# A change to a kernel

A Trainium2 kernel in raw Bass. Each change is traced through the code before it is run; then its result is given, and at the end why.

## The inputs

From the reference program:

~~~python
kernel_name = 'mk_prb_d1_jaxref_r8_b76f73'
~~~

The reference program's inputs, by name, type and shape:

~~~text
L0_attn_u: float32 [4, 512, 128]
L0_attn_W_in: float32 [128, 812]
L0_attn_W_out: float32 [256, 128]
L0_attn_dt_bias: float32 [4]
L0_attn_B_bias: float32 [4, 128]
L0_attn_C_bias: float32 [4, 128]
L0_attn_B_norm_w: float32 [128]
L0_attn_C_norm_w: float32 [128]
L0_attn_D: float32 [4]
L0_ffn_Wr: float32 [128, 16]
L0_ffn_br: float32 [16]
L0_ffn_W1: float32 [16, 128, 512]
L0_ffn_W3: float32 [16, 128, 512]
L0_ffn_W2: float32 [16, 512, 128]
L0_ffn_gamma: float32 [16, 128]
L0_ffn_beta: float32 [16, 128]
~~~

## The kernel

This version passes the check below. Parts that the changes do not touch are left out, as marked.

~~~python
import concourse.bass as bass
from concourse import mybir
from contextlib import ExitStack
def build(nc, A_u, A_Win, A_Wout, A_dtb, A_Bb, A_Cb, A_Bw, A_Cw, A_D, A_Wr, A_br, A_W1, A_W3, A_W2,
          A_gamma, A_beta, A_out):
    fp32, bf16, fp16, i32 = mybir.dt.float32, mybir.dt.bfloat16, mybir.dt.float16, mybir.dt.int32
    ALU = mybir.AluOpType
    ACT = mybir.ActivationFunctionType
    X = mybir.AxisListType.X
    P = 128
    NBATCH, SEQ, DM = A_u.shape
    NT = NBATCH * SEQ // P
    TB = SEQ // P
    T = NT * P
    NH, DS = A_Bb.shape
    DI = A_Wout.shape[0]
    HD = DI // NH
    NA = (A_Win.shape[1] - 2 * DI - 2 * DS - 3 * NH)
    NE, _, F = A_W1.shape
# ... lines 20 to 22 left out
    ZX, BC = 2 * DI, 2 * DS
    NARROW = 3 * NH + NA + NE
    WIDE = ZX + BC
    H = P // 2
    HALVES = (TOPK * T - NE) // H + NE
    NFULL = TOPK * T // P
    NMIX = NE // 2
    assert HALVES - 2 * NFULL <= 2 * NMIX
    NB = NFULL + NMIX
    NU = NFULL + 2 * NMIX
# ... lines 33 to 35 left out
    HALF = 3
    SLOTS = 2 * HALF
    FIVE, MIXED = 5, 2
    assert T <= 2048 and NA == 32
    assert NB == FIVE * NMIX and 2 * NB == FIVE * NT
    PRE = 10880
    WARM = 6
# ... lines 43 to 49 stand in the diff
    HALF_PI = 1.5707963267948966
    TINY = 1e-37
# ... lines 52 to 57 stand in the diff
        def sb(name, shape, dt=fp32):
            return ctx.enter_context(nc.sbuf_tensor(name, shape, dt))
        def sem(name):
            return ctx.enter_context(nc.semaphore(name))
        def sems(name, n):
            return [sem(f"{name}{j}") for j in range(n)]
        bank = [ctx.enter_context(nc.psum_tensor(f"bank{i}", [P, 512], fp32)) for i in range(8)]
# ... lines 65 to 67 left out
        w_in = sb("w_in", [P, WIDE + NARROW])
        w_out = sb("w_out", [P, 2, DM])
        bias_kq = sb("bias_kq", [P, 2, NH, DS])
        nw_kq = sb("nw_kq", [P, 2, DS])
        br = sb("br", [P, NE])
        dtb = sb("dtb", [P, NH])
        dskip = sb("dskip", [P, NH])
        ident = sb("ident", [P, P])
        iota_e = sb("iota_e", [P, NE])
        mhalf = sb("mhalf", [P, NT])
        half_pi = sb("half_pi", [P, 1])
        acc = sb("acc", [P, NT, DM])
        xnT = sb("xnT", [P, T])
# ... lines 81 to 83 left out
        eL = sb("eL", [P, 3, NT, NH])
        own = sb("own", [P, NT, NH])
        lnw = sb("lnw", [P, NT, NH])
        wstate = sb("wstate", [P, NT, NH])
        wtop = sb("wtop", [P, TOPK, NT])
        blk_e = sb("blk_e", [1, NU], i32)
# ... lines 90 to 92 left out
        rms = sb("rms", [P, 2])
        kq = sb("kq", [P, 2, NH, DS])
# ... lines 95 to 97 left out
        flat_rot = rot[:, :, :, :, :].rearrange("p r q h n -> p (r q h n)")
        kqT = sb("kqT", [P, 2, NH * P])
# ... lines 100 to 111 stand in the diff
        rows_end = xrow[:, :, :].rearrange("p t c -> p (t c)")
        gl = rows_end[:, 0:F]
# ... lines 114 to 118 left out
        mv = sb("mv", [P, 2])
        rstd = sb("rstd", [P, 1])
# ... lines 121 to 127 stand in the diff
        def scratch(shape, dt=fp32):
            n = 1
            for s in shape[1:]:
                n *= s
            flat = pre[:, :]
            words = n if dt not in (bf16, fp16) else (n + 1) // 2
            v = flat[:, used[0]:used[0] + words]
            used[0] += words
            if dt != fp32:
                v = v.bitcast(dt)
            if len(shape) == 3:
                v = v.rearrange("p (a b) -> p a b", b=shape[2])
            if len(shape) == 4:
                v = v.rearrange("p (a b c) -> p a b c", b=shape[2], c=shape[3])
            return v
# ... lines 143 to 146 left out
        tri_h = scratch([P, P], bf16)
        ones_h = scratch([P, P], bf16)
# ... lines 149 to 151 left out
        dump = scratch([P, NB])
        val_h = scratch([P, NQ], fp16)
# ... lines 154 to 159 stand in the diff
        negm = scratch([P, NT])
        rx = scratch([P, NT])
# ... lines 162 to 188 left out
        comb = scratch([P, NT, NE])
# ... lines 190 to 198 left out
        base = scratch([P, NE])
        zer = scratch([P, NE])
        at_full, at_mix, full_n, mix_n, behind = (scratch([P, 1]) for _ in range(5))
# ... lines 202 to 215 left out
        cut_ = kq[:, :, :, :].rearrange("p q h n -> p (q h n)")[:, 0:TB * NH * NA]
        combT = sb("combT", [NE, 4, TB * P])
        assert used[0] <= PRE, used[0]
# ... lines 219 to 233 stand in the diff
            "dtp_ready"))
        pos_used, gidx_ready, sidx_ready, blk_e_ready = (sem(n) for n in (
# ... lines 236 to 248 stand in the diff
        f = {n: sem("f_" + n) for n in fnames.split()}
        blk_in, gam_in, res_out = sems("f_blk_in", SLOTS), sems("f_gam_in", SLOTS), sems("f_res_out", SLOTS)
        up_in, w2_in = sems("f_up_in", SETS), sems("f_w2_in", SETS)
        res_in = sems("res_in", 4)
        fin_ready, fin_step, out_done = (sem(n) for n in ("fin_ready", "fin_step", "out_done"))
# ... lines 254 to 256 left out
        def bc(ap, n, k):
            v = ap.unsqueeze(k + 1)
            shape = list(v.shape)
            shape[k + 1] = n
            return v.to_broadcast(shape)
# ... lines 262 to 271 left out
        def sets(b):
            u = b + mixes(b)
            return (u, u + 1) if mixed(b) else (u,)
        def user(u):
            return [b for b in range(NB) if u in sets(b)][0]
        def expert(u):
            b = user(u)
            return NFULL + 2 * mixes(b) + u - sets(b)[0] if mixed(b) else entry(b)
        def gammas(b):
            return sum(32 if mixed(c) else 16 for c in range(b % SLOTS, b + 1, SLOTS))
# ... lines 282 to 292 stand in the diff
                eng.wait_ge(xnA_ready, BY_ACT.index(b) * TB + t % TB + 1)
            else:
                eng.wait_ge(xnV_ready, (b - len(BY_ACT)) * TB + t % TB + 1)
        @block.sync
        def _(sp_):
# ... lines 298 to 301 left out
            sp_.dma_start(w_in[:, WIDE:WIDE + NARROW - NE], A_Win[:, WIDE:]).then_inc(win_in, 16)
            sp_.dma_start(w_in[:, WIDE + NARROW - NE:], A_Wr).then_inc(win_in, 16)
# ... lines 304 to 320 left out
            def load(u):
                b, slot, old = user(u), u % SETS, u - SETS
                part = u - sets(b)[0]
                e = sp_.value_load(blk_e[0:1, expert(u):expert(u) + 1], min_val=0, max_val=NE - 1)
                if old >= 0:
                    sp_.wait_ge(f["h3_psum"], user(old) + 1)
                for n, w in enumerate((A_W1, A_W3)):
                    sp_.dma_start(w_up[:, slot, n, :], w[bass.ds(e, 1)].rearrange("o d f -> d (o f)"))\
                        .then_inc(up_in[slot], 16)
                again(sp_, f["yc_ready"], b - SLOTS + 1)
                lo, hi = (part * H, (part + 1) * H) if mixed(b) else (0, P)
                sp_.dma_start(gam[lo:hi, b % SLOTS, :], A_gamma[bass.ds(e, 1), :].to_broadcast([hi - lo, DM]))\
                    .then_inc(gam_in[b % SLOTS], 16)
                if old >= 0:
                    sp_.wait_ge(f["y_psum"], user(old) + 1)
                sp_.dma_start(w2[:, slot, :, :], A_W2[bass.ds(e, 1)].rearrange("o (c p) d -> p (o c) d", p=P))\
# ... lines 337 to 354 stand in the diff
                        sp_.wait_ge(res_out[b % SLOTS], 16 * nth(b, SLOTS))
                    sp_.wait_ge(s["sd_ready"], NT)
                p0, p1 = PARTS[q], PARTS[q + 1]
                for k in range(TOPK):
# ... lines 359 to 361 left out
                    sp_.dma_start(dst[:, p0:p1, :], rv[:, p0:p1, :]).then_inc(res_in[q], 16)
            out_v = A_out.rearrange("b (j p) d -> p (b j) d", p=P)
            for q in range(4):
                sp_.wait_ge(fin_ready, q + 1)
                sp_.dma_start(out_v[:, PARTS[q]:PARTS[q + 1], :], acc[:, PARTS[q]:PARTS[q + 1], :])\
                    .then_inc(out_done, 16)
            sp_.wait_ge(out_done, 64)
        @block.gpsimd
        def _(pool):
            g = nc.gpsimd
            n = [0]
            def link(ins):
                n[0] += 1
# ... lines 375 to 390 stand in the diff
                if b in BY_ACT:
                    link(g.tensor_tensor(rx[:, c], vx[:, c], mhalf[:, c], ALU.pow))
                    g.tensor_tensor(nmr[:, c], negm[:, c], rx[:, c], ALU.mult).then_inc(rstd_ready, 1)
                else:
                    g.tensor_tensor(rx[:, c], vx[:, c], mhalf[:, c], ALU.pow).then_inc(rstd_ready, 1)
# ... lines 396 to 442 left out
            def cut_rows(t):
                q = [t0 <= t < t1 for t0, t1 in ROWS].index(True)
                pool.wait_ge(l_in[q], 16)
                rows = decay[:, t, :].rearrange("p (h i) -> p h i", i=P)
                g.affine_select(out=rows, in_=rows, compare_op=ALU.is_gt, fill=NEG,
                                base=0, pattern=[[0, NH], [1, P]], channel_multiplier=-1).then_inc(rows_cut, 1)
            def square_own(t):
                again(pool, decay_done, t)
                g.affine_select(out=own_sq[:, :, :], in_=bc(own[:, t, :], P, 1), compare_op=ALU.is_equal, fill=0.0,
                                base=0, pattern=[[0, NH], [1, P]], channel_multiplier=-1).then_inc(own_ready, 1)
            def gather(b):
                if not exists(b):
                    return
                again(pool, f["blkT_psum"], b - SLOTS + 1)
# ... lines 457 to 477 stand in the diff
                pool.wait_ge(s["q0_ready"], t + 1)
                pool.wait_ge(s["trig_ready"], t + 1)
                again(pool, s["k_rot"], 2 * t)
                sn = bc(trig[:, 0, :, :], 2, 0)
# ... lines 482 to 487 stand in the diff
                pool.wait_ge(f["ve_ready"], b + 1)
                again(pool, f["res_ready"], b)
                g.tensor_tensor(rstd[:, :], mv[:, 1:2], mhalf[:, 0:1], ALU.pow).then_inc(f["rstd_ready"], 1)
            def store(b):
# ... lines 492 to 494 left out
                g.indirect_dma_start(out=res_dram, in_=res[:, b % HALF, :], in_offset=None,
                                     out_offset=bass.IndirectOffsetOnAxis(ap=sidx[:, entry(b):entry(b) + 1], axis=0))\
                    .then_inc(res_out[b % SLOTS], 16)
            def iteration(t, first, second, blocks):
                b0, b1, b2 = blocks
                if b0 is not None:
                    finish(b0 - 2)
                if first:
                    rms_pow(t)
                if b0 is not None:
                    gather(b0 + SLOTS)
                    store(b0 - 2)
                if first:
                    rot_sine(t)
                if b1 is not None:
                    finish(b1 - 2)
                    gather(b1 + SLOTS)
                    store(b1 - 2)
                if b2 is not None:
                    finish(b2 - 2)
                    gather(b2 + SLOTS)
# ... lines 516 to 528 stand in the diff
                    for j in range(TB):
                        t = b * TB + j
                        wait_xn(pe, t)
                        nc.tensor.transpose(bank[b][:, j * P:(j + 1) * P], xrow[:, t, :], ident[:, :])\
                            .then_inc(xnT_psum, 1)
                if b:
                    pe.wait_ge(win_in, 32)
                    pe.wait_ge(xnT_ready, b)
                    for t in range((b - 1) * TB, b * TB):
                        c = (t % per) * NARROW
# ... lines 539 to 545 stand in the diff
            for d in range(1, NT):
                m(bank[0][:, d * NE:NT * NE], ones_h[:, :],
                  both_h[:, 0:NT - d, :].rearrange("p t e -> p (t e)"), start=False, stop=(d == NT - 1))
            for t in range(NT):
                last = m(bank[1][:, 0:NE], ones_h[:, :], both_h[:, t, :], start=(t == 0), stop=(t == NT - 1))
            last.then_inc(pos_psum, 1)
            pe.wait_ge(bet_ready, 1)
# ... lines 553 to 556 left out
            m(o4[:, :, 0:TB - 1, :], wrap[:, :], b4[:, :, 1:TB, :], start=False, stop=True).then_inc(betn_psum, 1)
            pe.wait_ge(adt_ready, 1)
            a_v = adt.rearrange("p t h -> p (t h)")
            m(bank[2][:, 0:W], tri, a_v, start=True, stop=True)
# ... lines 561 to 570 stand in the diff
                if b == 0:
                    pe.wait_ge(omb_ready, 1)
                if b == 1:
                    pe.wait_ge(lrow_ready, 1)
                if b >= 2:
                    pe.wait_ge(theta_ready, b - 1)
# ... lines 577 to 579 left out
                m(bank[3 - b % 2][:, P:], ones, q, start=False, stop=True).then_inc(theta_psum, 1)
            def invert(k):
                pe.wait_ge(hot_ready, k + 1)
                if k == 0:
                    pe.wait_ge(combT_ready, NBATCH)
                for t in range(NT):
                    q = k * NT + t
# ... lines 587 to 608 stand in the diff
            def turn_kq(t):
                pe.wait_ge(s["k_rot"], 2 * (t + 1))
                again(pe, s["sd_ready"], t)
# ... lines 612 to 618 stand in the diff
            def state_product(t):
                pe.wait_ge(s["xs_ready"], t + 1)
                again(pe, s["state_ready"], t)
                for h in range(NH):
                    last = m(bank[1][:, DI + h * HD:DI + (h + 1) * HD], kq[:, 0, h, :], xs_w[:, h, :],
                             start=True, stop=True)
                last.then_inc(s["state_psum"], 1)
            def scores(u):
                pe.wait_ge(s["kT_ready"], u + 1)
                pe.wait_ge(s["qT_ready"], u + 1)
                for h in range(NH):
                    last = m(bank[2][:, h * P:(h + 1) * P], kqT[:, 0, h * P:(h + 1) * P],
# ... lines 631 to 659 stand in the diff
                    m(bank[3][:, 0:DM], yT[:, c * P:(c + 1) * P], w_out[:, c, :], start=(c == 0), stop=False)
                m(bank[3][:, 0:DM], combT[:, u // TB, u % TB * P:(u % TB + 1) * P], beta_e[:, :],
                  start=False, stop=True).then_inc(s["out_psum"], 1)
            def turn_block(b):
                if exists(b):
                    pe.wait_ge(blk_in[b % SLOTS], 16 * nth(b, SLOTS))
# ... lines 666 to 669 left out
            def up(b, n, out, done):
                if mixed(b):
                    for c in range(2):
                        lo, hi = c * F // 2, (c + 1) * F // 2
# ... lines 674 to 718 left out
            def iteration(t, first, second, blocks):
                b0, b1, b2 = blocks
                begins, ends_ = t == 0, t == NT
# ... lines 722 to 753 left out
                if first:
                    turn_kq(t)
                if b2 is not None:
                    rise(b2)
                    down(b2 - 1)
# ... lines 759 to 766 stand in the diff
        @block.scalar
        def _(act):
            a = nc.scalar.activation
            nc.scalar.preload_act_table_set("natural_log_exp_and_others")
            for b in range(NBATCH):
# ... lines 772 to 792 left out
            a(sp_e, sp_x, ACT.Exp, scale=-1.0).then_inc(spe_ready, 1)
# ... lines 794 to 796 left out
            a(sp_r, sp_l, ACT.Exp, scale=-1.0).then_inc(spr_ready, 1)
            act.wait_ge(top_in, 1)
            a(e2, m2, ACT.Exp).then_inc(top_out, 1)
            act.wait_ge(betn_psum, 1)
            a(omb.rearrange("p t h -> p (t h)"), bank[3][:, 0:NT * NH], ACT.Identity, bias=1.0, scale=-1.0)\
                .then_inc(omb_ready, 1)
            act.wait_ge(L_psum, 1)
            a(eL[:, :, :, :].rearrange("p a t h -> p (a t h)"), bank[2][:, 0:3 * NT * NH], ACT.Exp)\
# ... lines 805 to 822 stand in the diff
                again(act, s["rot_pool"], 2 * t)
                a(trig[:, 0, :, :].rearrange("p h n -> p (h n)"), theta[:, t, :], ACT.Sin, scale=TWO_PI)
                a(trig[:, 1, :, :].rearrange("p h n -> p (h n)"), ang[:, :], ACT.Sin, scale=-TWO_PI,
                  bias=half_pi[:, 0:1]).then_inc(s["trig_ready"], 1)
            def squares(t):
                act.wait_ge(s["bc_psum"], t + 1)
                again(act, s["k_rot"], 2 * t)
                for n in range(2):
                    a(flat_rot[:, n * DS:(n + 1) * DS], bank[1][:, n * DS:(n + 1) * DS], ACT.Square,
                      accum_out=ms[:, n:n + 1]).then_inc(s["sq_done"], 1)
            def out_kq(t):
                act.wait_ge(s["kT_psum"], t + 1)
                a(kqT[:, 0, :], bank[2][:, :], ACT.Copy).then_inc(s["kT_ready"], 1)
                act.wait_ge(s["qT_psum"], t + 1)
                a(kqT[:, 1, :], bank[3][:, :], ACT.Copy).then_inc(s["qT_ready"], 1)
            def weigh(t):
                act.wait_ge(s["zx_psum"], t + 1)
                if t == 0:
# ... lines 841 to 865 stand in the diff
                    again(act, f["h3_psum"], b - 1)
                    a(blkT[:, b % 2, :], bank[6][:, 0:P], ACT.Copy).then_inc(f["blkT_ready"], 1)
            def silu(b):
                if exists(b):
                    act.wait_ge(f["h1_psum"], b + 1)
                    again(act, f["hm_ready"], b)
                    a(gl, bank[4][:, :], ACT.Silu).then_inc(f["gl_ready"], 1)
            def out_h(b):
                if mixed(b):
                    act.wait_ge(f["turned_psum"], mixes(b) + 1)
                    again(act, f["y_psum"], b - FIVE + 1)
                    a(hT[:, :], bank[6][:, :], ACT.Copy).then_inc(f["turned"], 1)
# ... lines 878 to 885 left out
            def iteration(t, first, second, blocks):
                b0, b1, b2 = blocks
                begins = t == 0
                if begins:
                    nc.scalar.preload_act_table_set("silu_and_others")
                    act.wait_ge(rest_in, 16 * 8)
                    act.wait_ge(perm_psum, 1)
                    squares(t)
                    out_block(b0)
                    out_block(b1)
                if first:
                    sines(t)
                if begins:
                    weigh(t)
                    gates(t)
# ... lines 901 to 906 stand in the diff
                            out_block(b + 1)
                        silu(b)
                        out_h(b - 1)
                        scale_y(b - 2)
                if b2 is not None:
                    out_block(b2 + 1)
                if first:
# ... lines 914 to 925 stand in the diff
            v = nc.vector
            tt, ts, stt = v.tensor_tensor, v.tensor_scalar, v.scalar_tensor_tensor
# ... lines 928 to 1011 left out
            def one_hots(k):
# ... lines 1013 to 1015 left out
                tt(lane_h[k], bc(iota_l, NT, 0), bc(lan_h[:, k, :], P, 1), ALU.is_equal).then_inc(hot_ready, 1)
            def pick_experts():
# ... lines 1018 to 1022 left out
                link(ts(behind[0:NU], full_n[0:NU], NE - 0.5, -float(NE), ALU.is_gt, ALU.mult))
                link(tt(mix_n[0:NU], mix_n[0:NU], behind[0:NU], ALU.add))
                link(tt(full_n[0:NU], full_n[0:NU], mix_n[0:NU], ALU.add))
                ts(full_n[0:NU], full_n[0:NU], float(NE - 1), None, ALU.min).then_inc(expert_ready, 1)
            one_hots(0)
# ... lines 1028 to 1034 stand in the diff
            dve.wait_ge(perm_psum, 1)
            won = bank[6][:, 0:NB]
# ... lines 1037 to 1043 left out
            def cut_turns(b):
                dve.wait_ge(theta_psum, b + 1)
# ... lines 1046 to 1065 left out
            last.then_inc(turns_ready, 1)
# ... lines 1067 to 1070 left out
            def mean_square(t):
                dve.wait_ge(s["sq_done"], 2 * (t + 1))
# ... lines 1073 to 1087 stand in the diff
                dve.wait_ge(s["trig_ready"], t + 1)
                cs = bc(trig[:, 1, :, :], 2, 0)
                x1, x2 = kq[:, :, :, 0:NA], kq[:, :, :, NA:2 * NA]
# ... lines 1091 to 1098 left out
            def mask(u):
                dve.wait_ge(decay_done, u + 1)
                dve.wait_ge(s["score_psum"], u + 1)
                if u + 1 < NT:
                    dve.wait_ge(s["k0_ready"], u + 2)
# ... lines 1104 to 1115 stand in the diff
                    dve.wait_ge(wstate_ready, 1)
                tt(state[:, :, :], state[:, :, :], bc(eL[:, 2, u, :], HD, 1), ALU.mult).then_inc(s["state_dec"], 1)
            def carry(u):
                dve.wait_ge(s["state_psum"], u + 1)
# ... lines 1120 to 1138 stand in the diff
            def product(b):
# ... lines 1140 to 1159 left out
            def iteration(t, first, second, blocks):
                b0, b1, b2 = blocks
                if t == 0:
                    dve.wait_ge(rest_in, 16 * 8)
                if first and t > 0:
                    token(t)
                if b0 is not None:
                    norm_y(b0 - 2)
                if not first:
                    norm_y(b1 - 2)
                if t >= 2:
# ... lines 1171 to 1176 stand in the diff
                if second:
                    mask(t - 1)
                if b1 is not None and first:
                    norm_y(b1 - 2)
                if first:
# ... lines 1182 to 1199 stand in the diff
                    product(b2)
            weave(iteration)
            d = decay[:, :, :].rearrange("p t c -> p (t c)")
            def add_results(q):
                dve.wait_ge(s["acc_done"], PARTS[q + 1])
# ... lines 1205 to 1236 left out
~~~

## The check

Each version is built for the chip and then run in the instruction-level simulator with its race detector on. The run must end, and the outputs must be finite and agree with the reference within bounds. A version can fail by a data race, a semaphore race, a deadlock, NaN or inf, wrong values, a read of memory that it has not written, or a refusal by the build. The simulator fills memory that was never written with NaN and refuses most reads of bytes that still belong to an earlier tile. The race detector takes semaphore waits and drains, with what follows from them, as order. Queue order serves between TensorE's matmuls and transposes, except in the row-tile case below; on another engine it does not order a compute instruction's write after an earlier compute instruction's read, whatever the distance. It also counts as data races, when nothing orders them, two engines on one PSUM bank and 32-partition quadrant, reads included; two matmuls from different row tiles of one tiling mode into one bank and quadrant; and two Pool instructions in which different Q7 cores both read or both write the same 16 partitions, the cores being counted from each operand's start partition. A wait on an engine's compute instruction covers its earlier compute instructions. Most reads of SBUF or PSUM bytes last written under another tensor's name are refused, padding included.

## Change 1, to the kernel above

~~~diff
--- before.py
+++ after.py
@@ -43,7 +43,8 @@
     WARM_ROUTING = 18
     EPS = 1e-5
     A_FLOOR = 1e-4
-    ROWS = ((0, 2), (2, 4), (4, 8), (8, 12), (12, 16))
+    SUMMED = 8
+    ROWS = ((8, 10), (10, 12), (12, 14), (14, 16))
     MAGIC = 1.5 * 2.0 ** 23
     INV_2PI = 0.15915494309189535
     TWO_PI = 6.2831845
@@ -52,6 +53,7 @@
     NEG = -1e30
     xn_dram = nc.dram_tensor("xn_dram", [T, DM], fp32, kind="Internal").ap()
     l_dram = nc.dram_tensor("l_dram", [NT, NH * P], fp32, kind="Internal").ap()
+    e_dram = nc.dram_tensor("e_dram", [NT, NH * P], fp32, kind="Internal").ap()
     res_dram = nc.dram_tensor("res_dram", [NRES, DM], fp32, kind="Internal").ap()
     ctx = ExitStack()
     with ctx:
@@ -100,12 +102,13 @@
         sd = sb("sd", [P, NH, P])
         bn_kq = sd[:, 0:2, :]
         own_sq = sb("own_sq", [P, NH, P])
-        x_w = sb("x_w", [P, NH, HD])
+        x_w = sb("x_w", [P, 2, NH, HD])
         xs_w = sb("xs_w", [P, NH, HD])
-        xd_w = sb("xd_w", [P, NH, HD])
-        gate = sb("gate", [P, DI])
-        ysum = sb("ysum", [P, NH, HD])
+        gate = sb("gate", [P, 2, DI])
         yT = sb("yT", [P, DI])
+        e_row = sb("e_row", [P, 2, NH * P])
+        qs = sb("qs", [P, NH * P])
+        w_skip = sb("w_skip", [P, DI])
         state = sb("state", [P, NH, HD])
         blk = sb("blk", [P, SLOTS, DM])
         blkT = sb("blkT", [P, 2, P])
@@ -121,7 +124,8 @@
         flat_sd = sd[:, :, :].rearrange("p h i -> p (h i)")
         tri = flat_sd[:, 0:P]
         adt = flat_sd[:, P:P + NT * NH].rearrange("p (t h) -> p t h", h=NH)
-        warm = flat_sd[:, 2 * P:4 * P].bitcast(bf16)
+        ident_h = flat_sd[:, P + NT * NH:2 * P].bitcast(bf16)
+        neg_h = flat_sd[:, 2 * P:4 * P].bitcast(bf16).rearrange("p (h i) -> p h i", i=P)
         assert NT * NH == P // 2
         pre = sb("pre", [P, PRE])
         used = [0]
@@ -154,6 +158,7 @@
         blk_h = scratch([P, TOPK, NT], fp16)
         lan_h = scratch([P, TOPK, NT], fp16)
         lrow = scratch([P, P])
+        erow = scratch([P, P])
         stats = scratch([P, NT, 6])
         mvx = scratch([P, NT, 2])
         vx = scratch([P, NT])
@@ -219,15 +224,16 @@
         x_in = sems("x_in", NBATCH)
         win_in, small_in, rest_in, xn_out, l_out = (sem(n) for n in (
             "win_in", "small_in", "rest_in", "xn_out", "l_out"))
-        l_in = sems("l_in", len(ROWS))
+        e_out = sem("e_out")
+        l_in, e_in = sems("l_in", len(ROWS)), sems("e_in", 2)
         consts_set, later_set, pool_step, dve_step, act_step = (sem(n) for n in (
             "consts_set", "later_set", "pool_step", "dve_step", "act_step"))
         var_ready, rstd_ready, xnA_ready, xnV_ready, xnT_psum, xnT_ready, nar_psum, nar_ready = (sem(n) for n in (
             "var_ready", "rstd_ready", "xnA_ready", "xnV_ready", "xnT_psum", "xnT_ready", "nar_psum", "nar_ready"))
         spt_ready, spe_ready, spu_ready, spl_ready, spr_ready, bete_ready, bet1_ready = (sem(n) for n in (
             "spt_ready", "spe_ready", "spu_ready", "spl_ready", "spr_ready", "bete_ready", "bet1_ready"))
-        adt_ready, L_psum, L_exp, L_copied, lrow_ready, bet_ready, betn_psum, omb_ready, turns_ready, theta_psum, theta_ready = (
-            sem(n) for n in ("adt_ready", "L_psum", "L_exp", "L_copied", "lrow_ready", "bet_ready", "betn_psum", "omb_ready",
+        adt_ready, L_psum, L_exp, L_copied, lrow_ready, erow_ready, bet_ready, betn_psum, omb_ready, turns_ready, theta_psum, theta_ready = (
+            sem(n) for n in ("adt_ready", "L_psum", "L_exp", "L_copied", "lrow_ready", "erow_ready", "bet_ready", "betn_psum", "omb_ready",
                              "turns_ready", "theta_psum", "theta_ready"))
         top_in, top_out, both_ready, pos_psum, hot_ready, perm_psum, expert_ready, expert_psum, dtp_ready = (sem(n) for n in (
             "top_in", "top_out", "both_ready", "pos_psum", "hot_ready", "perm_psum", "expert_ready", "expert_psum",
@@ -236,13 +242,13 @@
             "pos_used", "gidx_ready", "sidx_ready", "blk_e_ready"))
         comb_ready, combT_psum, combT_ready, turns_cut = (sem(n) for n in (
             "comb_ready", "combT_psum", "combT_ready", "turns_cut"))
-        g_ready, lng_ready, wstate_ready, lnw_ready, rows_cut, decay_ready, own_ready, decay_done = (
-            sem(n) for n in ("g_ready", "lng_ready", "wstate_ready", "lnw_ready", "rows_cut", "decay_ready", "own_ready",
+        g_ready, lng_ready, wstate_ready, lnw_ready, rows_cut, arm_psum, skip_ready, decay_ready, own_ready, decay_done = (
+            sem(n) for n in ("g_ready", "lng_ready", "wstate_ready", "lnw_ready", "rows_cut", "arm_psum", "skip_ready", "decay_ready", "own_ready",
                              "decay_done"))
-        names = ("zx_psum bc_psum sq_done ms_ready rms_ready bn_ready k0_ready q0_ready ang_ready"
+        names = ("zx_psum bc_psum sq_done ms_ready rms_ready k0_ready q0_ready ang_ready"
                  " trig_ready rot_dve rot_pool k_rot kT_psum qT_psum kT_ready qT_ready"
-                 " score_psum sd_ready x_ready xd_ready xs_ready gate_ready inter_psum intra_psum state_psum"
-                 " state_dec state_ready y1_ready y2_ready y3_ready y_ready yT_psum yT_ready out_psum acc_done")
+                 " score_psum sd_ready x_ready xs_ready gate_ready qs_ready inter_psum intra_psum state_psum bcw_ready"
+                 " state_dec state_ready y_ready out_psum acc_done")
         s = {n: sem(n) for n in names.split()}
         fnames = ("blkT_psum blkT_ready h1_psum h3_psum gl_ready hm_ready y_psum"
                   " st_ready mv_ready ve_ready rstd_ready yc_ready res_ready turned_psum turned")
@@ -282,11 +288,12 @@
         def again(eng, sem_, v):
             if v > 0:
                 eng.wait_ge(sem_, v)
+        def blocks_of(t):
+            b0 = FIVE * (t // 2) + 2 * (t % 2)
+            return list(range(b0, b0 + 2 + t % 2))
         def weave(iteration):
             for t in range(NT + 1):
-                b0 = FIVE * (t // 2) + 2 * (t % 2)
-                n = 2 + t % 2
-                iteration(t, t < NT, t > 0, [b0 + j if j < n else None for j in range(3)])
+                iteration(t, t < NT, t > 0, (blocks_of(t) + [None])[0:3])
         def wait_xn(eng, t):
             b = t // TB
             if b in BY_ACT:
@@ -337,18 +344,25 @@
                     .then_inc(w2_in[slot], 16)
             sp_.wait_ge(lrow_ready, 1)
             sp_.dma_start(l_dram.rearrange("t (h i) -> (t h) i", i=P), lrow[0:NT * NH, :]).then_inc(l_out, 16)
+            sp_.wait_ge(erow_ready, 1)
+            sp_.dma_start(e_dram.rearrange("t (h i) -> (t h) i", i=P), erow[0:NT * NH, :]).then_inc(e_out, 16)
             sp_.wait_ge(l_out, 16)
-            def load_rows(q):
-                t0, t1 = ROWS[q]
+            for q, (t0, t1) in enumerate(ROWS):
                 sp_.dma_start(decay[:, t0:t1, :], l_dram[t0:t1, :].unsqueeze(0).to_broadcast([P, t1 - t0, NH * P]))\
                     .then_inc(l_in[q], 16)
-            for q in range(3):
-                load_rows(q)
+            def load_row(t):
+                again(sp_, s["qs_ready"], t - 1)
+                sp_.dma_start(e_row[:, t % 2, :], e_dram[t:t + 1, :].to_broadcast([P, NH * P])).then_inc(e_in[t % 2], 16)
+            sp_.wait_ge(e_out, 16)
+            load_row(0)
+            load_row(1)
             sp_.wait_ge(blk_e_ready, 1)
-            for u in range(NU):
-                load(u)
-                if u < 2:
-                    load_rows(3 + u)
+            for t in range(NT):
+                for b in blocks_of(t):
+                    if t >= 2 and b == blocks_of(t)[0]:
+                        load_row(t)
+                    for u in sets(b):
+                        load(u)
             for q in range(4):
                 if q == 0:
                     for b in range(NB - SLOTS, NB):
@@ -375,16 +389,19 @@
                 ins.then_inc(pool_step, 1)
                 pool.wait_ge(pool_step, n[0])
             for m, v in ((ident, 0.0), (ones, 1.0), (tri, 1.0), (low, 1.0), (shift, 0.0), (wrap, 0.0),
-                         (mhalf, -0.5), (warm, 1.0), (ones_h, 1.0), (tri_h, 1.0), (half_pi, HALF_PI)):
+                         (mhalf, -0.5), (ident_h, 0.0), (ones_h, 1.0), (tri_h, 1.0), (half_pi, HALF_PI)):
                 last = g.memset(m[:, :], v)
+            g.memset(neg_h[:, :, :], 0.0)
             link(g.iota(iota_e[:, :], [[1, NE]], base=0, channel_multiplier=0, allow_small_or_imprecise_dtypes=True))
             for m, cmp, fill, b0, cm, step in (
-                    (ident, ALU.not_equal, 1.0, 0, 1, -1),
+                    (ident, ALU.not_equal, 1.0, 0, 1, -1), (ident_h, ALU.not_equal, 1.0, 0, 1, -1),
                     (tri, ALU.is_ge, 0.0, 0, -1, 1), (tri_h, ALU.is_ge, 0.0, 0, -1, 1),
                     (low, ALU.is_gt, 0.0, 0, 1, -1), (shift, ALU.not_equal, 1.0, -1, 1, -1),
                     (wrap, ALU.not_equal, 1.0, P - 1, P, -1)):
                 g.affine_select(out=m[:, :], in_=m[:, :], compare_op=cmp, fill=fill, base=b0,
                                 pattern=[[step, P]], channel_multiplier=cm).then_inc(consts_set, 1)
+            g.affine_select(out=neg_h[:, :, :], in_=neg_h[:, :, :], compare_op=ALU.is_gt, fill=NEG, base=0,
+                            pattern=[[0, NH], [1, P]], channel_multiplier=-1).then_inc(consts_set, 1)
             for b in range(NBATCH):
                 c = slice(b * TB, (b + 1) * TB)
                 pool.wait_ge(var_ready, b + 1)
@@ -457,21 +474,21 @@
                 g.indirect_dma_start(out=blk[:, b % SLOTS, :], out_offset=None, in_=xn_dram,
                                      in_offset=bass.IndirectOffsetOnAxis(ap=gidx[:, entry(b):entry(b) + 1], axis=0))\
                     .then_inc(blk_in[b % SLOTS], 16)
-            for t in range(ROWS[-1][0]):
+            for t in range(SUMMED, NT):
                 cut_rows(t)
+            pool.wait_ge(rest_in, 16 * 8)
+            g.tensor_tensor(w_skip[:, :].rearrange("p (h d) -> p h d", d=HD),
+                            w_in[:, DI:2 * DI].rearrange("p (h d) -> p h d", d=HD), bc(dskip[:, :], HD, 1), ALU.mult)\
+                .then_inc(skip_ready, 1)
             pool.wait_ge(xn_out, 16 * NBATCH)
             pool.wait_ge(gidx_ready, 1)
-            for b in range(2):
-                gather(b)
-            for t in range(ROWS[-1][0], NT):
-                cut_rows(t)
-            for b in range(2, SLOTS):
+            for b in range(SLOTS):
                 gather(b)
             square_own(0)
             pool.wait_ge(sidx_ready, 1)
             def rms_pow(t):
                 pool.wait_ge(s["ms_ready"], t + 1)
-                again(pool, s["bn_ready"], t)
+                again(pool, s["q0_ready"], t)
                 g.tensor_tensor(rms[:, :], ms[:, :], mhalf[:, 0:2], ALU.pow).then_inc(s["rms_ready"], 1)
             def rot_sine(t):
                 pool.wait_ge(s["k0_ready"], t + 1)
@@ -482,6 +499,11 @@
                 x1, x2 = kq[:, :, :, 0:NA], kq[:, :, :, NA:2 * NA]
                 g.tensor_tensor(rot[:, 1], x2, sn, ALU.mult).then_inc(s["rot_pool"], 1)
                 g.tensor_tensor(rot[:, 3], x1, sn, ALU.mult).then_inc(s["rot_pool"], 1)
+            def weigh_q(t):
+                pool.wait_ge(s["qT_ready"], t + 1)
+                pool.wait_ge(e_in[t % 2], 16 * (t // 2 + 1))
+                again(pool, s["inter_psum"], t)
+                g.tensor_tensor(qs[:, :], kqT[:, 1, :], e_row[:, t % 2, :], ALU.mult).then_inc(s["qs_ready"], 1)
             def finish(b):
                 if not exists(b):
                     return
@@ -516,13 +538,15 @@
                     store(b2 - 2)
                 if t + 1 < NT:
                     square_own(t + 1)
+                if first:
+                    weigh_q(t)
             weave(iteration)
         @block.tensor
         def _(pe):
             m = nc.tensor.matmul
-            pe.wait_ge(consts_set, 6)
+            pe.wait_ge(consts_set, 8)
             for _ in range(WARM):
-                m(bank[7][:, :], ones_h[:, :], warm, start=True, stop=True)
+                m(bank[7][:, :], ones_h[:, :], neg_h[:, :, :].rearrange("p h i -> p (h i)"), start=True, stop=True)
             per = NT // 2
             for b in range(NBATCH + 1):
                 if b < NBATCH:
@@ -539,7 +563,7 @@
                         m(bank[4 + t // per][:, c:c + NARROW], xnT[:, t * P:(t + 1) * P], w_in[:, WIDE:],
                           start=True, stop=True).then_inc(nar_psum, 1)
             for _ in range(WARM_ROUTING):
-                m(bank[7][:, :], ones_h[:, :], warm, start=True, stop=True)
+                m(bank[7][:, :], ones_h[:, :], neg_h[:, :, :].rearrange("p h i -> p (h i)"), start=True, stop=True)
             pe.wait_ge(both_ready, 1)
             m(bank[0][:, 0:NT * NE], tri_h[:, :], both_h.rearrange("p t e -> p (t e)"),
               start=True, stop=False)
@@ -561,10 +585,20 @@
             m(bank[2][:, W:2 * W], low, a_v, start=True, stop=True)
             m(bank[2][:, 2 * W:3 * W], ones, a_v, start=True, stop=True)
             m(bank[2][0:W, 3 * W:3 * W + P], a_v, tri, start=True, stop=True).then_inc(L_psum, 1)
+            ARMS = (4, 5, 7)
+            def sum_decays(t):
+                out = bank[ARMS[t % 3]]
+                again(pe, decay_ready, t - 2)
+                for h in range(NH):
+                    m(out[:, h * P:(h + 1) * P], adt[:, t, h:h + 1].to_broadcast([P, P]), tri,
+                      start=(h == 0), stop=False)
+                m(out[:, :], ident_h[:, :], neg_h[:, :, :].rearrange("p h i -> p (h i)"),
+                  start=False, stop=True).then_inc(arm_psum, 1)
             def turn_comb(q):
                 pe.wait_ge(comb_ready, 1)
+                again(pe, combT_ready, q)
                 for c in range(TB):
-                    last = nc.tensor.transpose(bank[4 + q][0:NE, c * P:(c + 1) * P], comb[:, q * TB + c, :], ident[:, :])
+                    last = nc.tensor.transpose(bank[6][0:NE, c * P:(c + 1) * P], comb[:, q * TB + c, :], ident[:, :])
                 last.then_inc(combT_psum, 1)
             def sum_turns(b):
                 pe.wait_ge(turns_ready, 1)
@@ -587,22 +621,27 @@
                     last = m(bank[6][:, 0:NB], lane_h[k][:, t, :], row_h[:, q, :], start=(q == 0), stop=(q == NQ - 1))
                 if k == TOPK - 1:
                     last.then_inc(perm_psum, 1)
-            for q in range(NBATCH):
-                turn_comb(q)
+            for t in range(SUMMED):
+                sum_decays(t)
+                if 1 <= t <= NBATCH:
+                    turn_comb(t - 1)
             invert(0)
             pe.wait_ge(expert_ready, 1)
-            nc.tensor.transpose(bank[5][0:1, 0:NU], full_n[0:NU], ident[0:NU, 0:NU]).then_inc(expert_psum, 1)
+            nc.tensor.transpose(bank[1][0:1, 0:NU], full_n[0:NU], ident[0:NU, 0:NU]).then_inc(expert_psum, 1)
             invert(1)
             for b in range(NBATCH):
                 sum_turns(b)
             def project_zx(t):
                 again(pe, s["x_ready"], t)
-                again(pe, s["xd_ready"], t)
+                again(pe, s["gate_ready"], t)
                 again(pe, s["xs_ready"], t)
-                m(bank[0][:, :], xnT[:, t * P:(t + 1) * P], w_in[:, 0:ZX], start=True, stop=True)\
-                    .then_inc(s["zx_psum"], 1)
+                xt = xnT[:, t * P:(t + 1) * P]
+                m(bank[0][:, 0:DI], xt, w_in[:, DI:2 * DI], start=True, stop=True)
+                for c in range(2):
+                    last = m(bank[0][:, DI + c * P:DI + (c + 1) * P], w_in[:, c * P:(c + 1) * P], xt,
+                             start=True, stop=True)
+                last.then_inc(s["zx_psum"], 1)
             def project_bc(t):
-                again(pe, s["yT_ready"], t - 1)
                 again(pe, s["state_ready"], t - 1)
                 m(bank[1][:, 0:BC], xnT[:, t * P:(t + 1) * P], w_in[:, ZX:WIDE], start=True, stop=True)\
                     .then_inc(s["bc_psum"], 1)
@@ -612,7 +651,7 @@
                 for h in range(NH):
                     last = nc.tensor.transpose(bank[2][:, h * P:(h + 1) * P], kq[:, 0, h, :], ident[:, :])
                 last.then_inc(s["kT_psum"], 1)
-                again(pe, s["y2_ready"], t)
+                again(pe, s["y_ready"], t)
                 for h in range(NH):
                     last = nc.tensor.transpose(bank[3][:, h * P:(h + 1) * P], kq[:, 1, h, :], ident[:, :])
                 last.then_inc(s["qT_psum"], 1)
@@ -631,29 +670,28 @@
                              kqT[:, 1, h * P:(h + 1) * P], start=True, stop=True)
                 last.then_inc(s["score_psum"], 1)
             def inter(u):
+                again(pe, s["acc_done"], u)
+                pe.wait_ge(skip_ready, 1)
+                for c in range(2):
+                    m(bank[3][:, c * P:(c + 1) * P], w_skip[:, c * P:(c + 1) * P], xnT[:, u * P:(u + 1) * P],
+                      start=(c == 0), stop=False)
                 again(pe, s["state_ready"], u)
-                again(pe, s["acc_done"], u)
+                pe.wait_ge(s["qs_ready"], u + 1)
                 for h in range(NH):
-                    last = m(bank[3][:, DI + h * HD:DI + (h + 1) * HD], kqT[:, 1, h * P:(h + 1) * P],
-                             state[:, h, :], start=True, stop=True)
+                    lo, c = h % 2 * HD, h // 2 * P
+                    last = m(bank[3][lo:lo + HD, c:c + P], state[:, h, :], qs[:, h * P:(h + 1) * P],
+                             start=False, stop=False)
                 last.then_inc(s["inter_psum"], 1)
             def intra(u):
                 pe.wait_ge(s["sd_ready"], u + 1)
                 pe.wait_ge(s["x_ready"], u + 1)
                 for h in range(NH):
-                    last = m(bank[3][:, h * HD:(h + 1) * HD], sd[:, h, :], x_w[:, h, :], start=True, stop=True)
+                    lo, c = h % 2 * HD, h // 2 * P
+                    last = m(bank[3][lo:lo + HD, c:c + P], x_w[:, u % 2, h, :], sd[:, h, :], start=False,
+                             stop=(h >= NH - 2))
                 last.then_inc(s["intra_psum"], 1)
-            def turn_y(u):
+            def project_out(u):
                 pe.wait_ge(s["y_ready"], u + 1)
-                if u + 1 < NT:
-                    pe.wait_ge(s["state_ready"], u + 1)
-                for c in range(2):
-                    last = nc.tensor.transpose(
-                        bank[1][:, c * P:(c + 1) * P],
-                        ysum[:, :, :].rearrange("p h d -> p (h d)")[:, c * P:(c + 1) * P], ident[:, :])
-                last.then_inc(s["yT_psum"], 1)
-            def project_out(u):
-                pe.wait_ge(s["yT_ready"], u + 1)
                 if u + 1 < NT:
                     pe.wait_ge(s["qT_ready"], u + 2)
                 for c in range(2):
@@ -759,8 +797,6 @@
                     turn_block(b2 + 2)
                 if first:
                     state_product(t)
-                if second:
-                    turn_y(t - 1)
                 if ends_:
                     project_out(t - 1)
             weave(iteration)
@@ -805,18 +841,24 @@
                 .then_inc(L_exp, 1)
             a(L_s.rearrange("p t h -> p (t h)"), bank[2][:, 0:NT * NH], ACT.Copy).then_inc(L_copied, 1)
             a(lrow[0:NT * NH, :], bank[2][0:NT * NH, 3 * NT * NH:3 * NT * NH + P], ACT.Copy).then_inc(lrow_ready, 1)
+            act.wait_ge(lrow_ready, 1)
+            a(erow[0:NT * NH, :], lrow[0:NT * NH, :], ACT.Exp).then_inc(erow_ready, 1)
             act.wait_ge(g_ready, 1)
             a(lnG, gmax, ACT.Ln).then_inc(lng_ready, 1)
-            for q in range(NBATCH):
-                act.wait_ge(combT_psum, q + 1)
-                a(combT[:, q, :], bank[4 + q][0:NE, :], ACT.Copy).then_inc(combT_ready, 1)
             act.wait_ge(lnw_ready, 1)
             for t in range(NT):
-                act.wait_ge(rows_cut, t + 1)
+                if t >= SUMMED:
+                    act.wait_ge(rows_cut, t + 1 - SUMMED)
+                else:
+                    act.wait_ge(arm_psum, t + 1)
                 for h in range(NH):
                     d_h = decay[:, t, h * P:(h + 1) * P]
-                    last = a(d_h, d_h, ACT.Exp, bias=lnw[:, t, h:h + 1])
+                    last = a(d_h, d_h if t >= SUMMED else bank[(4, 5, 7)[t % 3]][:, h * P:(h + 1) * P], ACT.Exp,
+                             bias=lnw[:, t, h:h + 1])
                 last.then_inc(decay_ready, 1)
+                if 1 <= t <= NBATCH:
+                    act.wait_ge(combT_psum, t)
+                    a(combT[:, t - 1, :], bank[6][0:NE, :], ACT.Copy).then_inc(combT_ready, 1)
             def sines(t):
                 act.wait_ge(s["ang_ready"], t + 1)
                 again(act, s["k_rot"], 2 * t)
@@ -841,25 +883,16 @@
                     act.wait_ge(wstate_ready, 1)
                 again(act, s["state_psum"], t)
                 for h in range(NH):
-                    last = a(xs_w[:, h, :], bank[0][:, DI + h * HD:DI + (h + 1) * HD], ACT.Copy,
+                    last = a(xs_w[:, h, :], bank[0][:, h * HD:(h + 1) * HD], ACT.Copy,
                              scale=wstate[:, t, h:h + 1])
                 last.then_inc(s["xs_ready"], 1)
             def gates(t):
                 act.wait_ge(s["zx_psum"], t + 1)
-                again(act, s["y_ready"], t)
-                a(gate[:, :], bank[0][:, 0:DI], ACT.Silu).then_inc(s["gate_ready"], 1)
-                again(act, s["intra_psum"], t)
-                a(x_w[:, :, :].rearrange("p h d -> p (h d)"), bank[0][:, DI:2 * DI], ACT.Copy)\
+                again(act, s["y_ready"], t - 1)
+                a(gate[:, t % 2, :], bank[0][:, DI:2 * DI], ACT.Silu).then_inc(s["gate_ready"], 1)
+                again(act, s["intra_psum"], t - 1)
+                a(x_w[:, t % 2, :, :].rearrange("p h d -> p (h d)"), bank[0][:, 0:DI], ACT.Copy)\
                     .then_inc(s["x_ready"], 1)
-                again(act, s["y3_ready"], t)
-                for h in range(NH):
-                    last = a(xd_w[:, h, :], bank[0][:, DI + h * HD:DI + (h + 1) * HD], ACT.Copy,
-                             scale=dskip[:, h:h + 1])
-                last.then_inc(s["xd_ready"], 1)
-            def out_y(u):
-                act.wait_ge(s["yT_psum"], u + 1)
-                again(act, s["out_psum"], u)
-                a(yT[:, :], bank[1][:, 0:DI], ACT.Copy).then_inc(s["yT_ready"], 1)
             def out_block(b):
                 if exists(b):
                     act.wait_ge(f["blkT_psum"], b + 1)
@@ -901,6 +934,7 @@
                 elif first:
                     squares(t)
                     weigh(t)
+                    gates(t)
                 for b in (b0, b1):
                     if b is not None:
                         if not (begins and b is b0):
@@ -914,12 +948,8 @@
                     out_kq(t)
                 if b2 is not None:
                     silu(b2)
-                if first and not begins:
-                    gates(t)
                 if b2 is not None:
                     scale_y(b2 - 2)
-                if second:
-                    out_y(t - 1)
             weave(iteration)
         @block.vector
         def _(dve):
@@ -1028,7 +1058,7 @@
             pick_experts()
             one_hots(1)
             dve.wait_ge(expert_psum, 1)
-            v.tensor_copy(blk_e[:, :], bank[5][0:1, 0:NU]).then_inc(blk_e_ready, 1)
+            v.tensor_copy(blk_e[:, :], bank[1][0:1, 0:NU]).then_inc(blk_e_ready, 1)
             dve.wait_ge(dtp_ready, 1)
             link(tt(turns.rearrange("p t (h n) -> p t h n", n=NA), bc(nar[:, :, 3 * NH:3 * NH + NA], NH, 1),
                     bc(dtp, NA, 2), ALU.mult))
@@ -1073,15 +1103,17 @@
                 again(dve, s["rms_ready"], t)
                 ts(ms[:, :], ms[:, :], 1.0 / DS, EPS, ALU.mult, ALU.add).then_inc(s["ms_ready"], 1)
             def norm_kq(t):
+                dve.wait_ge(s["bcw_ready"], t + 1)
                 dve.wait_ge(s["rms_ready"], t + 1)
-                for q in range(2):
-                    last = stt(bn_kq[:, q, :], bank[1][:, q * DS:(q + 1) * DS], rms[:, q:q + 1], nw_kq[:, q, :],
-                               ALU.mult, ALU.mult)
-                last.then_inc(s["bn_ready"], 1)
-                dve.wait_ge(s["bn_ready"], t + 1)
                 again(dve, s["state_psum"], t)
-                tt(kq[:, 0], bc(bn_kq[:, 0, :], NH, 0), bias_kq[:, 0], ALU.add).then_inc(s["k0_ready"], 1)
-                tt(kq[:, 1], bc(bn_kq[:, 1, :], NH, 0), bias_kq[:, 1], ALU.add).then_inc(s["q0_ready"], 1)
+                for q, done in enumerate(("k0_ready", "q0_ready")):
+                    stt(kq[:, q], bc(bn_kq[:, q, :], NH, 0), rms[:, q:q + 1], bias_kq[:, q], ALU.mult, ALU.add)\
+                        .then_inc(s[done], 1)
+            def weigh_bc(t):
+                dve.wait_ge(s["sq_done"], 2 * (t + 1))
+                again(dve, s["intra_psum"], t - 1)
+                tt(bn_kq, bank[1][:, 0:BC].rearrange("p (q n) -> p q n", n=DS), nw_kq[:, :, :], ALU.mult)\
+                    .then_inc(s["bcw_ready"], 1)
             def rot_cosine(t):
                 dve.wait_ge(s["k0_ready"], t + 1)
                 dve.wait_ge(s["q0_ready"], t + 1)
@@ -1104,12 +1136,6 @@
                     dve.wait_ge(s["q0_ready"], u + 2)
                 tt(sd[:, :, :].rearrange("p h i -> p (h i)"), bank[2][:, :], decay[:, u, :], ALU.mult)\
                     .then_inc(s["sd_ready"], 1)
-            def from_state(u):
-                dve.wait_ge(s["inter_psum"], u + 1)
-                dve.wait_ge(s["intra_psum"], u + 1)
-                again(dve, s["yT_psum"], u)
-                tt(ysum[:, :, :], bank[3][:, DI:2 * DI].rearrange("p (h d) -> p h d", d=HD),
-                   bc(eL[:, 0, u, :], HD, 1), ALU.mult).then_inc(s["y1_ready"], 1)
             def fade(u):
                 dve.wait_ge(s["inter_psum"], u + 1)
                 if u == 0:
@@ -1120,19 +1146,11 @@
                 dve.wait_ge(s["state_dec"], u + 1)
                 tt(state[:, :, :], state[:, :, :], bank[1][:, DI:2 * DI].rearrange("p (h d) -> p h d", d=HD), ALU.add)\
                     .then_inc(s["state_ready"], 1)
-            def join(u):
+            def gate_y(u):
                 dve.wait_ge(s["intra_psum"], u + 1)
-                dve.wait_ge(s["y1_ready"], u + 1)
-                tt(ysum[:, :, :], ysum[:, :, :], bank[3][:, 0:DI].rearrange("p (h d) -> p h d", d=HD), ALU.add)\
-                    .then_inc(s["y2_ready"], 1)
-            def gate_y(u):
-                dve.wait_ge(s["y2_ready"], u + 1)
-                dve.wait_ge(s["xd_ready"], u + 1)
-                tt(ysum[:, :, :], ysum[:, :, :], xd_w[:, :, :], ALU.add).then_inc(s["y3_ready"], 1)
-                dve.wait_ge(s["y3_ready"], u + 1)
                 dve.wait_ge(s["gate_ready"], u + 1)
-                tt(ysum[:, :, :].rearrange("p h d -> p (h d)"), ysum[:, :, :].rearrange("p h d -> p (h d)"),
-                   gate[:, :], ALU.mult).then_inc(s["y_ready"], 1)
+                again(dve, s["out_psum"], u)
+                tt(yT[:, :], bank[3][:, 0:DI], gate[:, u % 2, :], ALU.mult).then_inc(s["y_ready"], 1)
             def add_out(u):
                 dve.wait_ge(s["out_psum"], u + 1)
                 tt(acc[:, u, :], acc[:, u, :], bank[3][:, 0:DM], ALU.add).then_inc(s["acc_done"], 1)
@@ -1171,6 +1189,7 @@
                     add_out(t - 2)
                 if first:
                     mean_square(t)
+                    weigh_bc(t)
                     norm_kq(t)
                 if b0 is not None:
                     product(b0)
@@ -1182,18 +1201,16 @@
                     rot_cosine(t)
                 if second and first:
                     fade(t - 1)
-                    carry(t - 1)
                 if first:
                     rotate(t)
+                if second and first:
+                    carry(t - 1)
                 if second:
-                    from_state(t - 1)
-                    join(t - 1)
+                    gate_y(t - 1)
                 if b1 is not None:
                     product(b1)
                 if b2 is not None:
                     norm_y(b2 - 2)
-                if second:
-                    gate_y(t - 1)
                 if t + 1 < NT:
                     diagonal(t + 1)
                 if b2 is not None:
~~~

### Trace

1. Hunks in order.
   - ROWS becomes four pairs over t=8..15, and SUMMED=8.
   - e_dram is added. x_w and gate gain two slots. xd_w and ysum go. e_row, qs and w_skip arrive.
   - ident_h and neg_h replace `warm` inside sd. erow joins `pre`.
   - Semaphores: l_in has 4; e_out, e_in(2), erow_ready, arm_psum, skip_ready, qs_ready and bcw_ready are new; bn, xd, y1–y3 and the yT pair are removed.
   - Sync: e_dram store, row loads, and a regrouped weight loop.
   - Pool: two new constants, w_skip, weigh_q.
   - PE: sum_decays in banks 4, 5, 7; turn_comb in bank 6; expert transpose in bank 1; z, inter and intra transposed; turn_y gone.
   - ACT: erow, decay from PSUM, gates early.
   - DVE: weigh_bc, a shorter norm_kq, gate_y.

2. Counts. Semaphores: eight added (e_in counts two), eight removed (one l_in, seven names), so the total holds. Constants: seven selects in the tuple list plus neg_h make 8, and PE waits `consts_set, 8`. The neg_h memset precedes the linked iota, so its select reads finished bytes.

3. Layout in sd: tri 0:128, adt 128:192, ident_h 192:256 (64 words, 128 bf16), neg_h 256:512 (512 bf16 = NH·P). No overlap. `bn_kq = sd[:, 0:2, :]` covers tri, adt and ident_h. Does weigh_bc(0) destroy them early? It waits `sq_done` 2. squares(0) follows, on ACT, the wait `arm_psum` 8, so the last sum_decays has read them, and its own wait `bc_psum` 1 covers PE's later reads of tri in sum_turns.

4. sum_decays values. The stationary adt column broadcast over 128 gives, in every row, the prefix sum that lrow holds. ident_h times neg_h adds -1e30 where i<=p, matching cut_rows. Only h=0 starts; the bits of the other columns are clear, so they overwrite, and the bf16 matmul accumulates. WARM now sums at most about 1.28e32, finite and never read.

5. Banks 4, 5, 7. t=3 waits decay_ready 1, t=7 waits 5: each slot's previous reader is covered. The nar columns were in banks 4 and 5; PE has waited adt_ready, which is downstream of nar, though the evacuating lines are left out. Afterwards, may `up` hit bank 4 while ACT still reads decay 6? `up` consumes blkT, which ACT writes after its whole decay loop. Covered.

6. Bank 6: turn_comb(q) waits combT_ready q, and invert(0) waits combT_ready NBATCH, so ACT has left the bank. ACT copies combT t-1 after decay t, for t=1..4. At t=2 PE waits combT_ready 1, which needs arms 0 and 1 and turn_comb(0), already issued. No cycle there.

7. Could lnw_ready close a cycle? PE now needs decay_ready, hence lnw_ready, before the expert transpose, while DVE waits expert_psum before blk_e. If lnw came after blk_e on DVE, that would hang. Its producer is left out. The printed DVE tail waits wstate_ready, which fits a Pool or ACT producer of that family, and g_ready already had to precede combT. The printed lines show no cycle.

8. Bank 1: the expert transpose follows expert_ready, set by DVE after its earlier position work. project_bc(0) follows sum_turns, whose turns_ready comes after the blk_e copy on DVE. A middle trip: project_bc(t) waits state_ready t-1, carry(t-2), which DVE issues after weigh_bc(t-1), so the earlier read is covered. For t=1 that wait is empty; turn_kq(0) waits k_rot 2, after weigh_bc(0). The project_bc call line is left out.

9. Transposed z. Bank 0 columns 0:256 take x, 256:512 take z as [di, token]. Each start clears bits only, and nothing accumulates. project_zx waits x_ready, gate_ready and xs_ready at t: all three readers. x_w slot t%2 waits intra_psum t-1, i.e. intra(t-2); gate waits y_ready t-1. Both exact.

10. Bank 3. The first skip matmul starts over 128 partitions; all others add or first-overwrite with clear bits. Head h lands at partition h%2·64, column h//2·128: di = 64h+d. Column tiles differ, K stays 128, so no row tiles meet. No stop matmul of intra writes columns 0:128, but by the Trainium skill's PSUM page last_mm has no observable effect on hardware, which does not settle the simulator. Whether scores(u), which waits qT_ready u+1, precedes inter(u) is in a left-out line.

11. weigh_q. qs waits inter_psum t before overwriting. kqT[:,1] is rewritten after qT_psum t+2, behind inter(t), which waited qs_ready t+1. load_row(t) waits qs_ready t-1, freeing slot t%2, so e_in is never shared by two flights; t=15 waits 16·8, and slot 1 receives eight loads. erow has a completion wait on lrow_ready before Exp; rows are t·NH+h, matching e_dram.

12. Hang search. Pool ends iteration t-1 with weigh_q(t-1), needing ACT's out_kq(t-1). PE iteration t then needs qs_ready t at inter(t-1). DVE gate_y(t-1) needs that intra, then turn_kq(t) needs y_ready t. ACT gates(t) needs only y_ready t-1 and intra_psum t-1. load_row(t) needs weigh_q(t-2), with no dependence on weights of trip t. The chain advances.

13. DVE hazards. weigh_bc(t) overwrites sd after intra_psum t-1, i.e. intra(t-2), the last reader of mask(t-2). mask(t-1) waits k0 and q0 at t+1, so norm_kq has finished reading bn_kq. weigh_bc(1) after norm_kq(0): rot_cosine(0) waited k0 and q0. kq rewriting waits state_psum t. rms is rewritten after q0_ready t. yT waits out_psum u.

14. w_skip: Pool waits rest_in 128, the gate ACT used for dskip; all operands are SBUF. That w_in's x columns belong to rest_in is in left-out lines.

15. Space: SBUF grows about 7 KiB; that total cannot be formed. `pre` grows 128 words under an unchanged PRE; the assert's sum is mostly unseen and stays a risk.

16. Weighing: no printed line shows a fault. The residual dangers are the PRE assert and the position of lnw. The riskiest new access is weigh_bc over tri, adt and ident_h, closed by the `bc_psum` wait in squares, passed on through `sq_done`, and by `intra_psum, t - 1`. The forecast is a pass.

Verdict before the run: it passes the check (chance of passing: 73 in 100).

### Result

The version passed the check.

## Why change 1 passed

A near version failed with a data race:

~~~text
PsumBankConflict: PSUM bank conflict (core 0): Activation READ(bank1) and the earlier DVE READ(bank1) both use PSUM bank 1, partitions 0-31, and nothing orders them: the earlier instruction is DVE instruction #134 and engine Activation is only synchronized with DVE instructions through #127.
Prior Instruction I-5329 : DVE TensorTensor wait:S[bc_psum]>=1 out=[dt.float32@sd_set:[[512, 128], [1, 256]]] in=[dt.float32@bank1_set:[[512, 128], [1, 256]], dt.float32@nw_kq_set:[[256, 128], [1, 256]]] op=AluOpType.mult  update:S[bcw_ready]++1
[cut]
~~~

From that version to this one (the hunks that bear on the fault; 4 others are left out):

~~~diff
--- before.py
+++ after.py
@@ -1110,5 +1111,5 @@
                         .then_inc(s[done], 1)
             def weigh_bc(t):
-                dve.wait_ge(s["bc_psum"], t + 1)
+                dve.wait_ge(s["sq_done"], 2 * (t + 1))
                 again(dve, s["intra_psum"], t - 1)
                 tt(bn_kq, bank[1][:, 0:BC].rearrange("p (q n) -> p q n", n=DS), nw_kq[:, :, :], ALU.mult)\
@@ -1188,6 +1189,6 @@
                     add_out(t - 2)
                 if first:
+                    mean_square(t)
                     weigh_bc(t)
-                    mean_square(t)
                     norm_kq(t)
                 if b0 is not None:
~~~

The easiest place to break was PSUM bank 1, columns 0:BC, which two engines read. `squares(t)` on ScalarE and `weigh_bc(t)` on VectorE both read the data that PE announces with `bc_psum`.

In the near version `weigh_bc` waited `bc_psum`, and the call stood before `mean_square(t)`. The message names the VectorE side: DVE instruction #134, `I-5329`, waiting `S[bc_psum]>=1`, so t=0. The other side is an Activation READ of bank1: `squares` is the only printed ScalarE reader of that bank, and the repair's `sq_done` counts its two reads. Activation was synchronized with DVE only through #127. The check's own text counts two engines on one bank and quadrant as a race, reads included. The Trainium skill's PSUM page says read-with-read raises `PSUM_COLLISION` on trn2.

Now `dve.wait_ge(s["sq_done"], 2 * (t + 1))` stands in `weigh_bc`, and `mean_square(t)`, which has the same wait, runs first. Both Square reads finish before the DVE read.

For t>=1 the next trip is ordered too. `weigh_bc(t)` precedes `carry(t-1)` on DVE. `project_bc(t+1)` waits `state_ready` t, and `squares(t+1)` waits `bc_psum` t+2. By the check's rule, a wait on an engine's compute instruction covers its earlier compute instructions. For t=0 the `state_ready` wait is empty; `squares(1)` also waits `k_rot` 2, whose counting lines are left out.

The trace in hindsight. The forecast was right, but no step tested ACT and DVE reading bank 1 together. Step 3 quoted `sq_done` 2 only to protect tri, adt and ident_h. Step 8 covered PE's rewrite of bank 1. The deciding line was thus cited for another reason.

One clause of step 12 is false. Step 12: "ACT gates(t) needs only y_ready t-1 and intra_psum t-1"; `gates` also waits `zx_psum` t+1.

Steps 5, 7, 8, 10, 14 and 15 rested partly on left-out lines. For u>=1 the doubt in step 10 closes in print: `acc_done` u follows `project_out(u-1)`, which waits `qT_ready` u+1. The pass settles, for the simulator, the PRE assert and the place of `lnw_ready`.

To carry over. When a read of a PSUM bank moves to another engine or to an earlier point, check that it and the other engine's read of the same bank and quadrant are ordered, one after the other, and not only both after the matmul that filled the bank.
